# A change to a kernel

A Trainium2 kernel in Tile. Each change is traced through the code before it is run; then its result is given, and at the end why.

## The inputs

From the reference program:

~~~python
kernel_name = 'mk_xattn_ffn_d4_seqx_r4_b090d6'
~~~

The reference program's inputs, by name, type and shape:

~~~text
x: float32 [2, 1024, 256]
ctx_1024: float32 [2, 77, 256]
fside_Bx16xSxS2_0: float32 [2, 16, 1024, 77]
mask_Bx1xS2_ik0: int32 [2, 1, 77]
mask_Bx1xSxS2_bf0: bool [2, 1, 1024, 77]
L0_xattn_Wq: float32 [1024, 256]
L0_xattn_bq: float32 [1024]
L0_xattn_Wk: float32 [1024, 256]
L0_xattn_bk: float32 [1024]
L0_xattn_Wv: float32 [1024, 256]
L0_xattn_bv: float32 [1024]
L0_xattn_Wo: float32 [256, 1024]
L0_xattn_bo: float32 [256]
L0_ffn_W_in: float32 [256, 1024]
L0_ffn_b_in: float32 [1024]
L0_ffn_W_out: float32 [1024, 256]
L0_ffn_b_out: float32 [256]
L1_xattn_Wq: float32 [256, 256]
L1_xattn_Wk: float32 [256, 256]
L1_xattn_Wv: float32 [256, 256]
L1_xattn_Wo: float32 [256, 256]
L1_xattn_W1: float32 [1024, 256]
L1_xattn_b1: float32 [1024]
L1_xattn_W2: float32 [256, 1024]
L1_xattn_b2: float32 [256]
L1_xattn_g1: float32 [256]
L1_xattn_be1: float32 [256]
L1_xattn_g2: float32 [256]
L1_xattn_be2: float32 [256]
L1_ffn_ln1_g: float32 [256]
L1_ffn_ln1_b: float32 [256]
L1_ffn_w_qkv: float32 [256, 768]
L1_ffn_b_qkv: float32 [768]
L1_ffn_w_o: float32 [256, 256]
L1_ffn_b_o: float32 [256]
L1_ffn_ln2_g: float32 [256]
L1_ffn_ln2_b: float32 [256]
L1_ffn_gate_w: float32 [256, 8]
L1_ffn_gate_b: float32 [8]
L1_ffn_W1: float32 [8, 256, 1024]
L1_ffn_b1: float32 [8, 1024]
L1_ffn_W2: float32 [8, 1024, 256]
L1_ffn_b2: float32 [8, 256]
L2_ffn_Wg: float32 [256, 8]
L2_ffn_bg: float32 [8]
L2_ffn_W1: float32 [8, 256, 1024]
L2_ffn_b1: float32 [8, 1024]
L2_ffn_W2: float32 [8, 1024, 256]
L2_ffn_b2: float32 [8, 256]
L3_xattn_wq: float32 [256, 256]
L3_xattn_bq: float32 [256]
L3_xattn_wk: float32 [256, 256]
L3_xattn_bk: float32 [256]
L3_xattn_wv: float32 [256, 256]
L3_xattn_bv: float32 [256]
L3_xattn_wo: float32 [256, 256]
L3_xattn_bo: float32 [256]
L3_ffn_Wr: float32 [256, 8]
L3_ffn_br: float32 [8]
L3_ffn_W1: float32 [8, 256, 1024]
L3_ffn_W2: float32 [8, 1024, 256]
~~~

## The kernel

This version passes the check below. Parts that the changes do not touch are left out, as marked.

~~~python
import math
from contextlib import ExitStack, nullcontext
import concourse.bass as bass
import concourse.tile as tile
from concourse import bass_isa, mybir
from concourse.masks import make_identity
from concourse._compat import with_exitstack
F32 = mybir.dt.float32
F32R = mybir.dt.float32r
I32 = mybir.dt.int32
U8 = mybir.dt.uint8
U32 = mybir.dt.uint32
BF16 = mybir.dt.bfloat16
AF = mybir.ActivationFunctionType
ALU = mybir.AluOpType
AX = mybir.AxisListType
PSUM = bass.MemoryType.PSUM
DRAM = bass.MemoryType.DRAM
P = 128
B, S, D = 2, 1024, 256
SK = 77
T = B * S
NT = T // P
NB = 4
TB = T // NB
NC = D // P
FF = 1024
NF = FF // P
E = 8
FB = 256
ZW = D + E
ROWS = T + FB
EPS = 1e-5
MAGIC = 12582912.0
# ... lines 35 to 40 stand in the diff
        )
    def banks(stack, name, bufs, side="left"):
        pool = stack.enter_context(
            tc.tile_pool(name=name, bufs=bufs, side=side, space=PSUM, reuse_waits="tile")
        )
        def bank(what, *dims):
            ps = pool.tile([P, 512], F32, tag=name, name=what)[:, : math.prod(dims or (512,))]
            if len(dims) > 1:
                axes = "abc"[: len(dims)]
                ps = ps.rearrange(
                    f"p ({' '.join(axes)}) -> p {' '.join(axes)}", **dict(zip(axes, dims))
                )
            return ps
        return bank
    const = sbuf(ctx, "const")
    resid = sbuf(ctx, "resid")
    rowp = sbuf(ctx, "rows", 5)
    small = sbuf(ctx, "small", 2)
    mm = banks(ctx, "mm", 2, "right")
    x_sb = resid.tile([P, NT, D], F32, name="x_sb")
    z_all = resid.tile([P, NT, ZW], F32, name="z_all")
    z_sb = z_all[:, :, :D]
    def big(pool, name):
        w = pool.tile([P, 2 * FF], F32, tag="wbig", name="w_" + name)
        w = w.rearrange("p (c f) -> p c f", f=a[name].shape[-1])
        return w, nc.sync.dma_start(w, a[name].rearrange("(c p) f -> p c f", p=P))
    def mid(name, pool, **kw):
        k, n = a[name].shape
        w = pool.tile([P, k // P, n], F32, name="w_" + name, **kw)
        nc.sync.dma_start(w, a[name].rearrange("(c p) f -> p c f", p=P))
        return w
    def column(name):
        shape = list(a[name].shape)
        t = const.tile(shape, F32, name="c_" + name)
        nc.scalar.dma_start(t, a[name])
        return t
    def row(name, dtype=F32):
        n = a[name].shape[-1]
        t = rowp.tile([P, n], dtype, tag=f"row{n}", name="r_" + name)
        nc.scalar.dma_start(t, a[name].partition_broadcast(P))
        return t
    x_dram = a["x"].rearrange("(t p) d -> p t d", p=P)
    out_dram = out.rearrange("(t p) d -> p t d", p=P)
    ctxT = const.tile([P, NC, B * SK], F32, name="ctxT")
    nc.sync.dma_start(ctxT, a["ctxT"].rearrange("(c p) k -> p c k", p=P))
    ident = const.tile([P, P], F32, name="ident")
    make_identity(nc, ident)
    rank = const.tile([P, E], F32, name="rank")
    for e in range(E):
# ... lines 90 to 95 stand in the diff
        nc.scalar.copy(hi, src)
        nc.vector.tensor_sub(lo, src, f32(hi))
    def split_biased(hi, lo, src, bias):
        nc.scalar.activation(hi, src, AF.Identity, bias=bias)
        nc.vector.scalar_tensor_tensor(lo, src, bias, f32(hi), ALU.add, ALU.subtract)
    def split_tile(pool, src, name, **kw):
        w = pool.tile([P, 2] + list(src.shape[1:]), F32R, name=name, tag=name, **kw)
        split(w[:, 0], w[:, 1], src)
        return w
    def mm3(ps, pairs):
        steps = [m for (lh, ll), (rh, rl) in pairs for m in ((lh, rh), (lh, rl), (ll, rh))]
        for n, (l, r) in enumerate(steps):
            nc.tensor.matmul(ps, l, r, start=(n == 0), stop=(n == len(steps) - 1))
    def parts(w, *idx):
        return tuple(w[(slice(None), p) + idx] for p in range(2))
    def moments(src, tiles, tag="mv"):
        mv = small.tile([P, len(tiles), 2], F32, tag=tag, name="mv", bufs=4)
        for j, t in enumerate(tiles):
            st = small.tile([P, 6], F32, tag="st", name="st", bufs=4)
            nc.vector.bn_stats(st, src[:, t, :])
            nc.vector.bn_aggr(mv[:, j, :], st)
        return mv
    def rsqrt(v, tag="rstd"):
        n = v.shape[-1]
        y = small.tile([P, n], F32, tag=tag, name="rstd", bufs=4)
        u = small.tile([P, n], F32, tag=f"{tag}_u", name="rstd_u", bufs=4)
        nc.vector.tensor_scalar(
            y.bitcast(I32), v.bitcast(I32), -0.5, 1597463007.0, ALU.mult, ALU.add
        )
        for _ in range(3):
            nc.vector.tensor_mul(u, y, y)
            nc.vector.scalar_tensor_tensor(u, u, -0.5, v, ALU.mult, ALU.mult)
            nc.vector.scalar_tensor_tensor(y, u, 1.5, y, ALU.add, ALU.mult)
        return y
    def stats(src, tiles):
        mv = moments(src, tiles)
# ... lines 132 to 137 left out
        nc.vector.scalar_tensor_tensor(r, mv[:, :, 0], -1.0, rstd, ALU.mult, ALU.mult)
        return r
    def normalise(dst, src, t, j, st):
        mv, rstd = st
        nc.vector.tensor_scalar(
            dst, src[:, t, :], mv[:, j, 0:1], rstd[:, j : j + 1], ALU.subtract, ALU.mult
        )
    def flip(bank, src, evac):
        pss = [bank("ps_t") for _ in range(NC)]
        for j in range(4):
            for c, ps in enumerate(pss):
                nc.tensor.transpose(
                    ps[:, j * P : (j + 1) * P], src[:, j, c * P : (c + 1) * P], ident
                )
        for c, ps in enumerate(pss):
            evac(c, ps)
    def layernorm_T(i, src, bank, zb, dst, g=None, b=None, pool=None):
        st = stats(src, range(4 * i, 4 * i + 4))
        for j in range(4):
            normalise(zb[:, j, :], src, 4 * i + j, j, st)
        def evac(c, ps):
            if g is not None:
                t = pool.tile([P, TB], F32, tag="aff", name="aff", bufs=1)
                nc.vector.tensor_scalar(t, ps, g[:, c : c + 1], b[:, c : c + 1], ALU.mult, ALU.add)
                ps = t
            split(dst[:, 0, c], dst[:, 1, c], ps)
        flip(bank, zb, evac)
    def z_block(pool, bufs=1):
        return pool.tile([P, 2, NC, TB], F32R, tag="zT", name="zT", bufs=bufs)
    def z_rows(pool):
        return pool.tile([P, 4, D], F32, tag="zb", name="zb", bufs=2)
    def add_row(dst, r):
        for t in range(NT):
            nc.gpsimd.tensor_add(dst[:, t, :], dst[:, t, :], r)
    bout0 = row("L0_b_out")
    magic = const.tile([P, 2], F32, name="magic")
# ... lines 174 to 180 stand in the diff
    def scales(s, inv, amax, top):
        nc.vector.tensor_scalar(amax, amax, 1e-8, None, ALU.max)
        nc.vector.reciprocal(s, amax)
        nc.vector.tensor_scalar(s, s, top, None, ALU.mult)
        nc.vector.tensor_scalar(inv, amax, 1.0 / top, None, ALU.mult)
    def whole_amax(parts_):
        m = small.tile([P, 1], F32, tag="am1", name="am1")
        nc.vector.tensor_reduce(m, parts_, AX.X, ALU.max)
        diagonal = small.tile([P, P], F32, tag="diag", name="diag", bufs=1)
        nc.vector.tensor_scalar(diagonal, ident, m, None, ALU.mult)
        ps = bank("ps_am", P)
        nc.tensor.matmul(ps, ones_f, diagonal, start=True, stop=True)
        r = small.tile([P, 1], F32, tag="am2", name="am2")
        nc.vector.tensor_reduce(r, ps, AX.X, ALU.max)
        return r
    def rounding(dst, src, s):
        nc.scalar.activation(dst, src, AF.Identity, bias=magic[:, 0:1], scale=s)
    def rounded(dst, src):
        nc.scalar.activation(dst, src, AF.Identity, bias=magic[:, 1:2])
    ones_f = f0.tile([P, P], F32, name="ones_f")
    nc.vector.memset(ones_f, 1.0)
    zam = f0.tile([P, NT], F32, name="zam")
    wi = f0.tile([P, NF], F32, name="wi")
    oi = f0.tile([P, NF], F32, name="oi")
    with ExitStack() as att:
        l0 = sbuf(att, "l0")
        wbig = sbuf(att, "wbig0", 4)
        load_x(0)
        WkT, _ = big(wbig, "L0_WkT")
        WqN, _ = big(wbig, "L0_Wq")
        load_x(1)
        WvT, _ = big(wbig, "L0_WvT")
        WoT, _ = big(wbig, "L0_WoT")
        load_x(2)
        load_x(3)
        kT = l0.tile([P, NF, B * SK], F32, name="kT0")
        vT = l0.tile([P, NF, B * SK], F32, name="vT0")
        def project_context(dst, w, bias):
            for f in range(NF):
                ps = bank("ps_kv")
                for c in range(NC):
                    nc.tensor.matmul(
# ... lines 223 to 226 left out
                        stop=(c == NC - 1),
# ... lines 228 to 232 left out
        def attention_scores(b):
# ... lines 234 to 236 left out
            for h in range(2):
                zT = z_block(l0, 2)
                layernorm_T(2 * b + h, x_sb, bank, z_rows(l0), zT)
                sc.append(bank("sc0"))
                mm3(sc[h][:SK], [(parts(G, c, keys), parts(zT, c)) for c in range(NC)])
                nc.vector.tensor_reduce(mx2[:SK, h : h + 1], sc[h][:SK], AX.X, ALU.max)
            psb = bank("ps_bq")
# ... lines 244 to 275 left out
        def attention_values(b, pr, sm):
            keys = slice(b * SK, (b + 1) * SK)
            ps = bank("ps_vo")
# ... lines 279 to 285 left out
            for t in range(0, NT // B, 2):
                po = bank("po0", 2, D)
# ... lines 288 to 317 left out
        G = l0.tile([P, 2, NC, B * SK], F32R, name="G0")
        for c in range(NC):
            ps = bank("ps_g")
# ... lines 321 to 329 left out
        Win_fd, _ = big(wbig, "L0_W_inT")
# ... lines 331 to 343 left out
        Win = f0.tile([P, NC, FF], F32R, name="Win_q")
        for c in range(NC):
            for h in range(2):
                ps = bank("ps_w")
# ... lines 348 to 367 left out
    with ExitStack() as hidden0:
# ... lines 369 to 378 left out
        for i in range(NB):
            zT = h0.tile([P, 2, NC, TB], F32R, tag="cut", name="zT", bufs=2)
            def round_z(c, ps):
                t = h0.tile([P, TB], F32, tag="zr", name="zr")
                nc.vector.tensor_scalar(t, ps, xs, MAGIC, ALU.mult, ALU.add)
                rounded(zT[:, 0, c], t)
                nc.vector.scalar_tensor_tensor(
                    zT[:, 1, c], t, MAGIC, f32(zT[:, 0, c]), ALU.subtract, ALU.subtract
                )
            flip(bank, z_sb[:, 4 * i : 4 * i + 4, :], round_z)
            for f in range(NF):
                ps = bank("ps_h")
                for n in range(4):
                    nc.tensor.matmul(
                        ps,
                        Win[:, n // 2, f * P : (f + 1) * P],
                        zT[:, n % 2, n // 2, :],
# ... lines 396 to 398 left out
                nc.scalar.activation(
                    hT[:, f, i * TB : (i + 1) * TB],
# ... lines 401 to 405 left out
                if f % 4 == 3:
                    at = 2 * i + f // 4
                    nc.vector.tensor_reduce(
                        ham[:, at : at + 1],
                        hT[:, f - 3 : f + 1, i * TB : (i + 1) * TB],
# ... lines 411 to 418 left out
        for i in range(NB):
            blk = slice(i * TB, (i + 1) * TB)
            pos = [bank("ps_o", D) for _ in range(4)]
            for h in range(2):
# ... lines 423 to 429 left out
                hq = h0.tile([P, 2, 4, TB], F32R, tag="cut", name="hq", bufs=2)
# ... lines 431 to 450 left out
    l0_stack.close()
    NK = -(-8 * SK // P)
    key_rows = [min(P, 8 * SK - ch * P) for ch in range(NK)]
    class ContextAttention:
# ... lines 455 to 464 left out
        def keys(self):
            self.ks = self.pool.tile([P, 2, 2, B * SK], F32R, name="ks")
            for s in range(2):
                ps = mm("ps_k", B * SK)
                for c in range(NC):
                    nc.tensor.matmul(
# ... lines 471 to 474 left out
                        stop=(c == NC - 1),
# ... lines 476 to 481 left out
        def prepare(self, b):
            kD = self.pool.tile([P, 2, 2, 8, SK], F32R, tag="kD", name="kD", bufs=2)
            for s in range(2):
                for p in range(2):
                    nc.gpsimd.tensor_mul(
                        kD[:, s, p],
                        f32(self.ks[:, s, p, b * SK : (b + 1) * SK])
                        .unsqueeze(1)
                        .to_broadcast([P, 8, SK]),
                        head_mask.unsqueeze(2).to_broadcast([P, 8, SK]),
                    )
            vD = self.pool.tile([P, 2, NK, 8, 17], F32, tag="vD", name="vD", bufs=2)
            ctxR = self.pool.tile([P, NC, 8, SK], F32, tag="once", name="ctxR")
            with self.order():
                for c in range(NC):
                    nc.sync.dma_start(
                        ctxR[:, c],
                        a["ctxT"][c * P : (c + 1) * P, b * SK : (b + 1) * SK]
                        .unsqueeze(1)
                        .to_broadcast([P, 8, SK]),
                    )
            for ch, n in enumerate(key_rows):
                ps = mm("ps_v", D)
                for c in range(NC):
                    nc.tensor.matmul(
# ... lines 507 to 510 left out
                        stop=(c == NC - 1),
# ... lines 512 to 518 left out
                nc.gpsimd.tensor_mul(
                    vD[:n, :, ch, :, 0:16],
                    vb[:n].rearrange("p (s j d) -> p s j d", s=2, d=16),
                    mask.unsqueeze(1).unsqueeze(3).to_broadcast([n, 2, 8, 16]),
                )
                nc.gpsimd.tensor_copy(
                    vD[:n, :, ch, :, 16], mask.unsqueeze(1).to_broadcast([n, 2, 8])
                )
            self.kD[b], self.vD[b] = kD, vD
        def run(self, res, keep=None):
            with ExitStack() as stack:
                cw = sbuf(stack, "cw", 3)
                score_bank, weight_bank = banks(stack, "ca_s", 3), banks(stack, "ca_t", 2)
                out_bank = banks(stack, "ca_o", 1)
                wq, wo = (mid(f"{self.name}_{w}", cw, bufs=1) for w in ("wq", "wo"))
# ... lines 534 to 539 left out
                def queries(i):
                    zT = zTs.pop(i)
                    qT = cw.tile([P, 2, 2, TB], F32R, tag="qT", name="qTc", bufs=2)
                    for s in range(2):
                        ps = mm("ps_q")
                        mm3(
                            ps,
                            [
                                (parts(wqs, c, slice(s * P, (s + 1) * P)), parts(zT, c))
                                for c in range(NC)
# ... lines 550 to 556 left out
                def scores(t, s):
# ... lines 558 to 562 left out
                    for g in range(2):
                        sp = score_bank("ps_s", 4, SK)
# ... lines 565 to 572 left out
                    mx = cw.tile([P, 8, 1], F32, tag="mx", name="mx", bufs=6)
                    nc.vector.tensor_reduce(mx[:, :, 0], sc, AX.X, ALU.max)
                    nc.gpsimd.tensor_sub(sc, sc, mx.to_broadcast([P, 8, SK]))
                    nc.scalar.activation(sc, sc, AF.Exp, scale=self.scale)
                    scs[t, s] = sc
                def transposes(t, s):
                    flat = scs.pop((t, s)).rearrange("p j k -> p (j k)")
                    pT = cw.tile([P, NK, P], F32, tag="pT", name="pT", bufs=3)
                    for chs in (range(4), range(4, NK)):
                        tp = weight_bank("ps_pt", 4, P)
                        for ch in chs:
                            n = key_rows[ch]
                            nc.tensor.transpose(
                                tp[:n, ch % 4, :], flat[:, ch * P : ch * P + n], ident
                            )
                        n, m = key_rows[chs[-1]], len(chs)
                        copy = nc.scalar.copy if (s == 0) == (m == 4) else nc.vector.tensor_copy
                        copy(pT[:n, chs[0] : chs[0] + m], tp[:n, :m])
                    pTs[t, s] = pT
                def weigh(t, s):
                    pT = pTs.pop((t, s))
                    if s == 0:
                        pos[t] = out_bank("ps_av", 2, 8 * 17)
                    po = pos[t]
                    for ch, n in enumerate(key_rows):
                        nc.tensor.matmul(
                            po[:, s],
                            pT[:n, ch, :],
                            self.vD[t // (NT // B)][:n, s, ch].rearrange("p j d -> p (j d)"),
                            start=(ch == 0),
                            stop=(ch == NK - 1),
                        )
                    if s == 1:
                        po = pos.pop(t).rearrange("p s (j d) -> p s j d", d=17)
                        rs = cw.tile([P, 2, 8, 1], F32, tag="rs", name="rs")
                        nc.vector.reciprocal(rs, po[:, :, :, 16:17])
# ... lines 609 to 614 stand in the diff
                done = None
                for n in range(len(units) + 3):
                    if n < len(units):
                        t, s = units[n]
                        scores(t, s)
                        if n % 8 == 2 and t // 4 + 1 < NB:
                            normal(t // 4 + 1)
                        if n % 8 == 4 and t // 4 + 1 < NB:
                            queries(t // 4 + 1)
                        if n == 5 and 1 not in self.kD:
                            self.prepare(1)
                    if 2 <= n < len(units) + 2:
                        transposes(*units[n - 2])
                    if done is not None:
                        project_out(cw, done[1], wo, res, done[0])
                        done = None
                    if 3 <= n:
                        o = weigh(*units[n - 3])
                        if o is not None:
                            done = units[n - 3][0], o
                project_out(cw, done[1], wo, res, done[0])
    def project_out(pool, o, wo, res, t):
        tp = mm("ps_ot")
        for c in range(NC):
            nc.tensor.transpose(tp[:, c * P : (c + 1) * P], o[:, c * P : (c + 1) * P], ident)
        oT = pool.tile([P, D], F32, tag="oT", name="oT", bufs=2)
        nc.scalar.copy(oT, tp[:, :D])
        ps = mm("ps_wo")
        for c in range(NC):
            nc.tensor.matmul(
                ps[:, :D], oT[:, c * P : (c + 1) * P], wo[:, c, :], start=(c == 0), stop=(c == NC - 1)
            )
        nc.vector.tensor_add(res[:, t, :], ps[:, :D], res[:, t, :])
    class Hidden:
        def __init__(self, pool, hidden_bank, out_bank, act, copy=nc.vector.tensor_copy):
            self.pool, self.act, self.copy, self.last = pool, act, copy, None
            self.hidden_bank, self.out_bank = hidden_bank, out_bank
        def block(self, zT, w1, bias, w2, use, between=lambda n: None):
            hT = self.pool.tile([P, 2, NF, FB], F32R, tag="hT", name="hT")
            for f in range(0, NF, 2):
                ps = self.hidden_bank("ps_h", 2, FB)
                h = self.pool.tile([P, 2, FB], F32, tag="h", name="h32", bufs=2)
                for j in range(2):
                    mm3(
                        ps[:, j, :],
                        [
                            (parts(w1, c, slice((f + j) * P, (f + j + 1) * P)), zT(c))
                            for c in range(NC)
# ... lines 663 to 687 left out
    def wide(t):
        return t.to_broadcast([P, t.shape[1], E])
    class Gates:
        def __init__(self, pool, n):
            self.pool, self.n = pool, n
        def tile(self, name, last=E):
            return self.pool.tile([P, self.n, last], F32, tag=f"{name}{self.n}", name="g_" + name)
        def first_equal(self, values, to, name):
            sel, rk = self.tile(name), self.tile("rk", 1)
            nc.vector.tensor_tensor(sel, values, wide(to), ALU.is_equal)
            nc.vector.tensor_mul(sel, sel, rank.unsqueeze(1).to_broadcast([P, self.n, E]))
# ... lines 699 to 705 left out
    def expert_bias(pool, i, ew, b2):
        ewT = pool.tile([E, TB], F32, tag="ewT", name="ewT")
        ps = mm("ps_ew")
# ... lines 709 to 719 left out
    class Routes:
# ... lines 721 to 755 left out
        def count_blocks(self):
# ... lines 757 to 775 left out
            nc.vector.scalar_tensor_tensor(
# ... lines 777 to 779 left out
                base2.unsqueeze(1).to_broadcast([P, NT, E]),
# ... lines 781 to 788 left out
            nc.vector.tensor_tensor(
                past,
                upto[:, E:].unsqueeze(1).to_broadcast([P, most, E]),
                count[:, :most].unsqueeze(2).to_broadcast([P, most, E]),
# ... lines 793 to 801 left out
            nc.vector.tensor_tensor(
                self.is_expert,
                count[:, :E].unsqueeze(1).to_broadcast([P, most, E]),
                eb.unsqueeze(2).to_broadcast([P, most, E]),
# ... lines 806 to 810 left out
        def numbers(self, ps, n, name):
# ... lines 812 to 815 left out
            nc.vector.scalar_tensor_tensor(
# ... lines 817 to 819 left out
                nobody.unsqueeze(1).to_broadcast([P, n // 2, 2]),
# ... lines 821 to 828 left out
        def to_rows(self, e):
            hot = self.pool.tile([P, P, NT], BF16, tag="to_row", name="to_row", bufs=2)
            nc.vector.tensor_tensor(
                hot,
                counts,
                self.row[:, e, :].unsqueeze(1).to_broadcast([P, P, NT]),
# ... lines 835 to 837 left out
        def to_columns(self, col, e, at, n):
            most = max(2, 2 * self.more, 2 * (self.most - self.more))
            is_col = self.pool.tile([P, most, NT], BF16, tag="is_col", name="is_col")[:, :n]
            nc.vector.tensor_tensor(
                is_col,
                counts[:, at : at + n, :],
                col[:, e, :].unsqueeze(1).to_broadcast([P, n, NT]),
# ... lines 845 to 847 left out
            nc.vector.tensor_mul(what[:, 0], is_col, tiles.unsqueeze(1).to_broadcast([P, n, NT]))
            nc.vector.tensor_scalar(what[:, 1], is_col, number, None, ALU.mult)
            return what
        def gather(self, ps, to_row, what, start=True, stop=True):
# ... lines 852 to 877 left out
    def run_blocks(name, raw, routes, idx, begin, end, zd, acc, act, bias, final, first=None):
# ... lines 879 to 919 left out
        def prepare(n):
# ... lines 921 to 928 left out
            else:
                sel = pool.tile([P, 2, E], F32, tag="ew_sel", name="ew_sel")
                nc.vector.tensor_mul(
                    sel,
                    g[:, :, D:],
                    routes.is_expert[:, n - E, :].unsqueeze(1).to_broadcast([P, 2, E]),
                )
                nc.vector.tensor_reduce(b["ew"], sel, AX.X, ALU.add)
            ps = mm("ps_bt", NC, FB)
            for c in range(NC):
# ... lines 939 to 942 left out
            b["zT"] = pool.tile([P, 2, NC, FB], F32R, tag="bzT", name="bzT")
            split(b["zT"][:, 0], b["zT"][:, 1], ps)
# ... lines 945 to 966 left out
        with ExitStack() as stack:
            pool = sbuf(stack, name, 2)
            hid = Hidden(pool, banks(stack, name + "h", 3), banks(stack, name + "o", 2), act)
# ... lines 970 to 974 left out
            for n in range(begin, end):
                b = state[n]
                fetch2(n)
                if n + 2 < end:
                    fetch1(n + 2)
                def between(f, n=n):
                    if n == begin and first is not None:
                        first(f)
                    if f < 2 and n > begin:
                        split_part(n - 1, "w2", range(2 * f, 2 * f + 2), 1)
                        if f == 0 and final:
                            state[n - 1]["x"] = pool.tile([P, 2, D], F32, tag="x", name="x_b")
                            take(state[n - 1]["x"], acc, state[n - 1]["idx"])
                    if f >= 2 and n + 1 < end:
                        split_part(n + 1, "w1", range(2 * f - 4, 2 * f - 2), 2)
                        if f == 3:
                            prepare(n + 1)
                hid.block(
                    lambda c, b=b: parts(b["zT"], c),
                    b["w1"].rearrange("p s (c f) -> p s c f", c=NC),
                    b.get("bias"),
                    lambda b=b: b["w2"].rearrange("p s (f d) -> p s f d", f=NF),
                    use_of(n),
                    between,
                )
            split_part(end - 1, "w2", range(4), 1)
            if final:
                state[end - 1]["x"] = pool.tile([P, 2, D], F32, tag="x", name="x_b")
                take(state[end - 1]["x"], acc, state[end - 1]["idx"])
            hid.flush()
    dram = ctx.enter_context(tc.tile_pool(name="dram", bufs=1, space=DRAM))
    logits = const.tile([P, NT, E], F32, name="logits")
    ew = const.tile([P, NT, E], F32, name="ew")
    chosen = const.tile([P, NT, E], BF16, name="chosen")
    class Experts:
        def __init__(self, name, src, affine, gate, bias, more, most, choice):
            self.name, self.src, self.affine, self.bias = name, src, affine, bias
            self.gate_w, self.gate_b = gate
            self.more, self.most, self.choice = more, most, choice
# ... lines 1014 to 1025 stand in the diff
                if self.affine is None:
                    normalise(zb[:, j, :], self.src, 4 * i + j, j, st)
                else:
                    (mv, rstd), (g, b) = st, self.affine
                    zj = zb[:, j, :]
                    nc.vector.scalar_tensor_tensor(
                        zj, self.src[:, 4 * i + j, :], mv[:, j, 0:1], g, ALU.subtract, ALU.mult
                    )
                    nc.vector.scalar_tensor_tensor(
                        zj, zj, rstd[:, j : j + 1], b, ALU.mult, ALU.add
                    )
            nc.sync.dma_start(
                self.zd[i * TB : (i + 1) * TB, :D].rearrange("(t p) d -> p t d", p=P), zb
            )
            flip(bank, zb, lambda c, p: copies[c](zT[:, c], p))
            pl = bank("ps_lg", 4, E)
            for j in range(4):
                for c in range(NC):
                    nc.tensor.matmul(
                        pl[:, j],
                        zT[:, c, j * P : (j + 1) * P],
                        self.gate_w[:, c, :],
                        start=(c == 0),
                        stop=(c == NC - 1),
                    )
            nc.vector.tensor_add(
                logits[:, 4 * i : 4 * i + 4, :],
                pl,
                self.gate_b.unsqueeze(1).to_broadcast([P, 4, E]),
            )
        def choose(self, pool, begin, end):
            at = slice(4 * begin, 4 * end)
            self.choice(Gates(pool, 4 * (end - begin)), logits[:, at], ew[:, at], chosen[:, at])
            nc.sync.dma_start(
                self.zd[begin * TB : end * TB, D:].rearrange("(t p) e -> p t e", p=P), ew[:, at]
            )
        def run(self, b2, act, final=False):
            name, more, most, zd, acc = self.name, self.more, self.most, self.zd, self.acc
            def keep_x(pool, i):
                if b2 is not None:
                    expert_bias(pool, i, ew, b2)
                nc.scalar.dma_start(
                    acc[i * TB : (i + 1) * TB].rearrange("(t p) d -> p t d", p=P),
                    x_sb[:, 4 * i : 4 * i + 4, :],
                )
            with ExitStack() as stack:
                raw = sbuf(stack, name + "w", 4, "right")
                gates = sbuf(stack, name + "r")
                more_bank = banks(stack, name + "m", 1)
# ... lines 1075 to 1097 left out
                if not final:
                    for i in range(NB):
                        nc.sync.dma_start(
                            x_sb[:, 4 * i : 4 * i + 4, :],
                            acc[i * TB : (i + 1) * TB].rearrange("(t p) d -> p t d", p=P),
# ... lines 1103 to 1110 left out
    ca1 = ContextAttention(
        "L1x", sbuf(ca_stack, "ca1", 1, "right"), (None,) * 3, biases, score_bias, 1.0, last_load
# ... lines 1113 to 1121 left out
    w1 = f1w.tile([P, 2, NC, FF], F32R, name="w1s")
    w2 = f1w.tile([P, 2, NF, D], F32R, name="w2s")
    with ExitStack() as f1_raw:
        wraw = sbuf(f1_raw, "wbig1", 2)
        for w, name in ((w1, "L1x_W1T"), (w2, "L1x_W2T")):
            r, _ = big(wraw, name)
# ... lines 1128 to 1161 left out
    def norm_twice(pool, i, st, dst):
# ... lines 1163 to 1165 left out
        def evac(c, ps):
            t = pool.tile([P, TB], F32, tag="aff", name="aff2", bufs=1)
# ... lines 1168 to 1173 left out
    score_bank = banks(sa_stack, "sa_s", 3)
# ... lines 1175 to 1178 left out
    def stack_tiles(pool, n):
        Q = pool.tile([P, S], F32R, name=f"Q{n}")
        K = [pool.tile([P, S], F32R, name=f"K{n}{g}") for g in range(2)]
        for g in range(2):
            nc.gpsimd.memset(f32(K[g][:96]), 0.0)
            nc.vector.tensor_copy(K[g][96:P], ones_at[96:P, g : g + 1].to_broadcast([32, S]))
        return Q, K
    stacks = [stack_tiles(saw, n) for n in range(2)]
    def z_batch():
        return saw.tile([P, 2, NC, S], F32R, tag="zTb", name="zTb")
    def half(zT, i):
        return zT[:, :, :, (i % 2) * TB : (i % 2 + 1) * TB]
    def project_heads(zT, s):
        qk = []
        for w, bias in ((wq1, bq1), (wk1, bk1)):
            d = saw.tile([P, 2, S], F32R, tag="qk", name="qk", bufs=2)
            for h in range(2):
                ps = mm("ps_qk")
                cols = slice(h * 512, (h + 1) * 512)
                mm3(
                    ps,
                    [(parts(w, c, slice(s * P, (s + 1) * P)), parts(zT, c, cols)) for c in range(NC)],
# ... lines 1201 to 1207 left out
    class Pair:
# ... lines 1209 to 1219 left out
        def maxima(self, t):
            for h in range(2):
                for g in range(2):
                    ps = score_bank("ps_s1")
# ... lines 1224 to 1233 left out
        def put_maxima(self):
# ... lines 1235 to 1237 left out
            for h in range(2):
# ... lines 1239 to 1242 left out
                ps = score_bank("ps_nm")
# ... lines 1244 to 1260 left out
        def weigh(self, vf, h, k2, pT):
# ... lines 1262 to 1271 left out
                    stop=(k2 == 3),
                )
            if k2 < 3:
                return
            oT = sap.tile([P, 512], F32, tag="oT1", name="oT1")
            nc.scalar.copy(oT, po)
            tp = mm("ps_on", 4, 64)
            for j in range(4):
                nc.tensor.matmul(
                    tp[:, j], oT[:, j * P : (j + 1) * P], halves, start=True, stop=True
                )
            tp = tp.rearrange("p j (g d) -> p j g d", d=32)
            rs = sap.tile([P, 4, 2, 1], F32, tag="rs", name="rs1")
            nc.vector.reciprocal(rs, tp[:, :, :, 16:17])
            nc.vector.tensor_mul(
                o[:, 4 * h : 4 * h + 4, 32 * self.n : 32 * self.n + 32].rearrange(
                    "p j (g d) -> p j g d", d=16
                ),
                tp[:, :, :, 0:16],
                rs.to_broadcast([P, 4, 2, 16]),
            )
    with ExitStack() as stack:
        pool = sbuf(stack, "f1", 2)
        hid = Hidden(pool, banks(stack, "f1h", 2), banks(stack, "f1o", 1), AF.Gelu, nc.scalar.copy)
        def ffn_input(i):
            zT = z_block(pool)
            zb = pool.tile([P, 4, D], F32, tag="zb", name="zb", bufs=1)
            layernorm_T(i, z_sb, mm, zb, zT, g1, be1, pool)
            for t in range(4 * i, 4 * i + 4):
                nc.gpsimd.tensor_add(z_sb[:, t, :], z_sb[:, t, :], b2x)
            return zT
        def ffn(i, zT, between=lambda n: None):
            for h in range(2):
                def use(j, po, t=4 * i + 2 * h):
                    nc.vector.tensor_add(z_sb[:, t + j, :], po, z_sb[:, t + j, :])
                cols = slice(h * FB, (h + 1) * FB)
                hid.block(
# ... lines 1309 to 1314 stand in the diff
        zT2 = ffn_input(2)
        for i in range(2):
            norm_twice(pool, i, norm_and_add(i), half(zTb, i))
        qk = project_heads(zTb, 0)
        pairs = [Pair(n, qk) for n in range(2)]
        for i in range(2, 4):
            ffn(i, zT2 if i == 2 else ffn_input(3))
        for t in range(8):
            pairs[0].maxima(t)
        pairs[0].put_maxima()
    f1_stack.close()
    weight_bank, heads_bank = banks(sa_left, "sa_w", 2), banks(sa_left, "sa_o", 1)
    sap = sbuf(sa_left, "sap")
    stacks += [stack_tiles(sap, n) for n in (2, 3)]
    halves = sap.tile([P, P // 2], F32, name="halves")
    nc.vector.tensor_add(halves, ident[:, : P // 2], ident[:, P // 2 :])
    o = sap.tile([P, 8, D], F32, name="os1")
    wo1 = split_tile(sap, mid("L1f_wo", saw, tag="once"), "wo1s")
    def value_tile():
        vf = sap.tile([P, 8, 16 * 17 + 15], F32, tag="vs", name="vs", bufs=2)
        nc.gpsimd.memset(vf, 1.0)
        return vf
    def values(vf, zT, t):
        ps = mm("ps_v1", D)
        toks = slice(t * P, (t + 1) * P)
        mm3(ps, [(parts(zT, c, toks), parts(wv1, c)) for c in range(NC)])
        nc.vector.tensor_add(
            vf[:, t, : 16 * 17].rearrange("p (h d) -> p h d", d=17)[:, :, 0:16],
            ps.rearrange("p (h d) -> p h d", d=16),
            bv1.rearrange("p (h d) -> p h d", d=16),
        )
    gb, bb = row("L1f_ln2_g"), row("L1f_ln2_b")
    def two_largest(g, lg, ew, chosen):
        m1 = g.row_max(lg, "m1")
        s1 = g.first_equal(lg, m1, "s1")
        rest = g.tile("rest")
        nc.vector.scalar_tensor_tensor(rest, s1, -3.0e38, lg, ALU.mult, ALU.add)
# ... lines 1352 to 1364 left out
    def project(i, bank):
        oT = saw.tile([P, 2, S], F32R, tag="qk", name="oT", bufs=2)
        oT = oT.rearrange("p s (c t) -> p s c t", c=NC)
        flip(
            bank, o[:, 4 * (i % 2) : 4 * (i % 2) + 4], lambda c, ps: split(oT[:, 0, c], oT[:, 1, c], ps)
        )
        for j in range(4):
            t = 4 * i + j
            ps = bank("ps_wo", D)
            mm3(ps, [(parts(oT, c, slice(j * P, (j + 1) * P)), parts(wo1, c)) for c in range(NC)])
# ... lines 1375 to 1384 left out
    turns += [(n, i) for h in range(2) for n in (N - 2, N - 1) for i in range(4 * h, 4 * h + 4)]
    for n, i in turns:
        if i == 0 and n + 3 < N:
            pairs.append(Pair(n + 3, qk))
        if n == 8 and i == 0:
            vf = vf2
        step = pairs[n].weights(vf, i // 4, i % 4)
        if late is not None:
            late()
        late = step
        while ahead < min(8 * N, 8 + 2 + LEAD * (8 * n + i + 1)) :
            pairs[ahead // 8].maxima(ahead % 8)
            ahead += 1
            if ahead % 8 == 0:
                pairs[ahead // 8 - 1].put_maxima()
        if n in (0, 4, 8) and i == 2:
            qk = project_heads(zTb, (n // 4 + 1) % 2)
        if n in (0, 1) and i == 4:
            st[2 + n] = norm_and_add(2 + n)
        if n in (2, 3) and i == 0:
            if n == 2:
                zTb = z_batch()
            norm_twice(sap, n, st[n], half(zTb, n))
        if n == 5:
            if i == 0:
                vf2 = value_tile()
            values(vf2, zTb, i)
        if (n, i) == (8, 1):
            project(0, mm)
            project(1, mm)
        if n == 9 and i == 5:
            ex1.start(sap)
        if n in (10, 11) and i == 3:
            ex1.block(sap, n - 10)
        if (n, i) == (N - 2, 5):
            project(2, score_bank)
        if (n, i) == (N - 1, 4):
# ... lines 1422 to 1427 stand in the diff
    sa_left.close()
    sa_stack.close()
    routing = sbuf(ctx, "routing", 1, "right")
    route = routing.tile([P, 2 * P + NT + 3], F32, name="route")
    nc.sync.dma_start(route, a["route"])
    before = routing.tile([P, P], BF16, name="before")
    nc.vector.tensor_copy(before, route[:, :P])
    ones = routing.tile([P, P], BF16, name="ones")
    nc.vector.memset(ones, 1.0)
    count = route[:, P : 2 * P]
    counts = routing.tile([P, P, NT], BF16, name="counts")
    nc.gpsimd.tensor_copy(counts, count.unsqueeze(2).to_broadcast([P, P, NT]))
    tiles = routing.tile([P, NT], BF16, name="tiles")
    nc.vector.tensor_copy(tiles, route[:, 2 * P : 2 * P + NT])
    number = route[:, 2 * P + NT : 2 * P + NT + 1]
    nobody = route[:, 2 * P + NT + 1 : 2 * P + NT + 3]
    ex1.run(b21, AF.Relu)
    gb2 = row("L2f_bg")
    gw2, b22 = column("L2f_Wg"), column("L2f_b2")
    def above_half(g, lg, ew, chosen):
        nc.vector.tensor_scalar(ew, lg, 0.0, None, ALU.is_gt)
        nc.vector.tensor_copy(chosen, ew)
        nc.scalar.activation(lg, lg, AF.Sigmoid)
        nc.vector.tensor_mul(ew, ew, lg)
    ex2 = Experts("L2f", x_sb, None, (gw2, gb2), True, 29, 56, above_half)
    mask_i = row("mask_ik", I32)
    negk = const.tile([P, B * SK], F32, name="negk")
    nc.vector.tensor_copy(negk, mask_i)
# ... lines 1456 to 1462 stand in the diff
        def normal(i):
            st = stats(x_sb, range(4 * i, 4 * i + 4))
            shift_ = shift(st)
            zb = z_rows(pool)
            for j in range(4):
                nc.scalar.activation(
                    zb[:, j, :],
                    x_sb[:, 4 * i + j, :],
                    AF.Identity,
                    bias=shift_[:, j : j + 1],
                    scale=st[1][:, j : j + 1],
                )
            zT = pool.tile([P, NC, TB], F32, tag="zT", name="zT2")
            flip(bank, zb, lambda c, p: nc.scalar.copy(zT[:, c], p))
            return zT
        def weights(i, zT):
            keys = slice(i // (NB // B) * SK, (i // (NB // B) + 1) * SK)
            ps = bank("ps_s", 4, SK)
            for j in range(4):
                for c in range(NC):
                    nc.tensor.matmul(
                        ps[:, j],
                        zT[:, c, j * P : (j + 1) * P],
                        ctxT[:, c, keys],
                        start=(c == 0),
                        stop=(c == NC - 1),
                    )
            sc = pool.tile([P, 4, SK], F32, tag="sc", name="sc2")
            nc.vector.scalar_tensor_tensor(
                sc,
                ps,
                1.0 / 16.0,
                negk[:, keys].unsqueeze(1).to_broadcast([P, 4, SK]),
                ALU.mult,
                ALU.add,
            )
# ... lines 1499 to 1511 left out
        def weigh(i, sc, rs):
            tp = bank("ps_t2", 4, P)
# ... lines 1514 to 1517 left out
            for j in range(4):
                t = 4 * i + j
                po = bank("ps_o2", D)
# ... lines 1521 to 1527 left out
        for n in range(NB + 3):
# ... lines 1529 to 1534 left out
            if 3 <= n:
                ex2.block(pool, n - 3, bank)
# ... lines 1537 to 1540 left out
    bq3, bk3 = column("L3x_bq"), column("L3x_bk")
    bv3, bo3 = row("L3x_bv"), row("L3x_bo")
    neg_c = const.tile([P, 1], F32, name="neg_c")
    nc.vector.memset(neg_c, -4e9)
    def masks(pool, t):
        mb = pool.tile([P, SK], U8, tag="mb", name="mb")
        nc.gpsimd.dma_start(mb, a["mask_bf"][t * P : (t + 1) * P])
        return mb
    def score_masked(sc, ps, side, h):
        nc.scalar.copy(sc, ps)
        nc.vector.copy_predicated(
            sc,
            side.unsqueeze(1).to_broadcast([P, 4, SK]),
            neg_c.unsqueeze(1).to_broadcast([P, 4, SK]),
        )
    ca_stack = ExitStack()
    ca3 = ContextAttention(
        "L3x", sbuf(ca_stack, "ca3", 1, "right"), (bq3, bk3, bv3), masks, score_masked, 0.25
    )
    ca3.keys()
    for b in range(B):
        ca3.prepare(b)
    ca3.run(x_sb)
    ca_stack.close()
    add_row(x_sb, bo3)
    gw3, gb3 = column("L3f_Wr"), row("L3f_br")
    def largest(g, lg, ew, chosen):
        m1 = g.row_max(lg, "m1")
        for t in (lg, m1):
            nc.vector.tensor_scalar(t, t, -87.0, None, ALU.max)
            nc.scalar.activation(t, t, AF.Exp, scale=-1.0)
            nc.vector.tensor_scalar(t, t, 1.0, None, ALU.add)
            nc.vector.reciprocal(t, t)
        s1 = g.first_equal(lg, m1, "s1")
        nc.vector.tensor_copy(chosen, s1)
        nc.vector.tensor_mul(ew, s1, wide(m1))
# ... lines 1577 to 1583 stand in the diff
            if i == 2:
                ex3.choose(pool, 0, 3)
        ex3.choose(pool, 3, 4)
    ex3.run(None, AF.Gelu, final=True)
def _constants():
    import numpy as np
    ones_at = np.zeros((P, 4), np.float32)
    for at in range(4):
        ones_at[96 + 2 * at : 98 + 2 * at, at] = 1
    head_mask = np.zeros((P, 8), np.float32)
    head_mask[np.arange(P), np.arange(P) // 16] = 1
    key_mask = np.zeros((5 * P, 8), np.float32)
    key_mask[np.arange(8 * SK), np.arange(8 * SK) // SK] = 1
    before = np.triu(np.ones((P, P), np.float32), 1)
    count = np.broadcast_to(np.arange(1, P + 1, dtype=np.float32), (P, P))
    tiles = np.broadcast_to(np.arange(NT, dtype=np.float32), (P, NT))
    nobody = np.arange(P, dtype=np.float32)[:, None] + T + 1 + np.array([0, P], np.float32)
    return {
        "route": np.concatenate([before, count, tiles, count.T[:, :1], nobody], axis=1),
        "ones_at": ones_at,
        "head_mask": head_mask,
        "key_mask": key_mask.reshape(5, P, 8).transpose(1, 0, 2),
    }
def _layout(i):
    import numpy as np
    i = {k: np.asarray(v) for k, v in i.items()}
    def part(v):
        return v.reshape(-1, P).T
    def line(v):
        return v.reshape(1, -1)
    def chunks(w):
        return w.reshape(2, P, -1).transpose(1, 0, 2)
    def first_layer(w, b=None):
        w = w.reshape(E, 2, P, FF).transpose(0, 2, 1, 3).reshape(E, P, 2 * FF)
        if b is not None:
            w = np.concatenate([w, b.reshape(E, NF, P).transpose(0, 2, 1)], axis=2)
        return w.reshape(E * P, -1)
# ... lines 1621 to 1706 left out
~~~

## The check

Each version is built for the chip and then run in the instruction-level simulator with its race detector on. The run must end, and the outputs must be finite and agree with the reference within bounds. A version can fail by a data race, a semaphore race, a deadlock, NaN or inf, wrong values, a read of memory that it has not written, or a refusal by the build. The simulator fills memory that was never written with NaN and refuses most reads of bytes that still belong to an earlier tile. Tile gives a tile its slot at its first write; tiles of one tag take their slots in the order in which the code first writes them, while other ready work may be reordered; a deadlock over slots is found when the kernel is built.

## Change 1, to the kernel above

~~~diff
--- before.py
+++ after.py
@@ -35,6 +35,7 @@
 @with_exitstack
 def tile_layers(ctx: ExitStack, tc: tile.TileContext, a, out: bass.AP):
     nc = tc.nc
+    WARM = {"0": 0, "L1x": 0, "f": 0, "t": 120, "2": 200, "L3x": 0, "g": 0}
     def sbuf(stack, name, bufs=1, side="left"):
         return stack.enter_context(
             tc.tile_pool(name=name, bufs=bufs, side=side, reuse_waits="tile")
@@ -90,6 +91,16 @@
         nc.vector.memset(rank[:, e : e + 1], float(E - e))
     head_mask, key_mask = column("head_mask"), column("key_mask")
     bq0, bk0, bv0, bin0 = (column(f"L0_{n}") for n in ("bq", "bk", "bv", "b_in"))
+    blank = const.tile([P, P], BF16, name="blank")
+    nc.vector.memset(blank, 0.0)
+    def keep_warm(bank, n):
+        if not n: return
+        ps = bank("ps_warm", 4, P)
+        with tc.high_priority(-100000):
+            for _ in range(n):
+                nc.tensor.matmul(
+                    ps, blank, blank.unsqueeze(1).to_broadcast([P, 4, P]), start=True, stop=True
+                )
     def f32(ap):
         return ap.bitcast(F32)
     def split(hi, lo, src):
@@ -174,7 +185,8 @@
     nc.vector.memset(magic[:, 0:1], MAGIC)
     nc.vector.memset(magic[:, 1:2], -MAGIC)
     l0_stack = ExitStack()
-    bank = banks(l0_stack, "l0ps", 6)
+    bank = banks(l0_stack, "l0ps", 5)
+    keep_warm(banks(l0_stack, "l0w", 1), WARM["0"])
     f0 = sbuf(l0_stack, "f0")
     def load_x(i):
         nc.sync.dma_start(x_sb[:, 4 * i : 4 * i + 4, :], x_dram[:, 4 * i : 4 * i + 4, :])
@@ -609,6 +621,7 @@
                         o = cw.tile([P, 2, 8, 16], F32, tag="o", name="oc")
                         nc.vector.tensor_mul(o, po[:, :, :, 0:16], rs.to_broadcast([P, 2, 8, 16]))
                         return o.rearrange("p s j d -> p (s j d)")
+                keep_warm(score_bank, WARM[self.name])
                 normal(0)
                 queries(0)
                 units = [(t, s) for t in range(NT) for s in range(2)]
@@ -1014,12 +1027,14 @@
             self.zd = dram.tile([ROWS, ZW], F32, name=name + "_zd")
             self.acc = dram.tile([ROWS, D], F32, name=name + "_acc")
         def start(self, pool):
-            zero = pool.tile([P, 2, ZW], F32, name="zero")
+            zero = pool.tile([P, NC * TB], F32, tag="gT", name="zero", bufs=1)[:, : 2 * ZW]
+            zero = zero.rearrange("p (h d) -> p h d", h=2)
             nc.gpsimd.memset(zero, 0.0)
             nc.scalar.dma_start(self.zd[T:].rearrange("(h p) d -> p h d", p=P), zero)
             nc.scalar.dma_start(self.acc[T:].rearrange("(h p) d -> p h d", p=P), zero[:, :, :D])
         def block(self, pool, i, bank=mm, copies=(nc.scalar.copy, nc.scalar.copy)):
-            zT = pool.tile([P, NC, TB], F32, tag="gT", name="gT", bufs=1)
+            zT = pool.tile([P, NC * TB], F32, tag="gT", name="gT", bufs=1)
+            zT = zT.rearrange("p (c t) -> p c t", c=NC)
             zb = z_sb[:, 4 * i : 4 * i + 4, :]
             st = stats(self.src, range(4 * i, 4 * i + 4))
             for j in range(4):
@@ -1309,6 +1324,7 @@
                     lambda c: parts(zT, c, cols), w1, b1x, lambda: w2, use, lambda n: between(4 * h + n)
                 )
             hid.flush()
+        keep_warm(score_bank, WARM["f"])
         zTb = z_batch()
         for i in range(2):
             ffn(i, ffn_input(i))
@@ -1422,6 +1438,7 @@
             ex1.block(sap, 2, score_bank)
             ex1.choose(sap, 0, 3)
     late()
+    keep_warm(score_bank, WARM["t"])
     project(3, score_bank)
     ex1.block(sap, 3, score_bank, (nc.scalar.copy, nc.vector.tensor_copy))
     ex1.choose(sap, 3, 4)
@@ -1456,7 +1473,8 @@
     nc.vector.tensor_scalar(negk, negk, -1e9, None, ALU.mult)
     with ExitStack() as stack:
         pool = sbuf(stack, "l2", 2)
-        bank = banks(stack, "l2ps", 6)
+        bank = banks(stack, "l2ps", 5)
+        keep_warm(banks(stack, "l2w", 1), WARM["2"])
         ex2.start(pool)
         ctx_sb = pool.tile([SK, B, D], F32, bufs=1, name="ctx_sb")
         nc.sync.dma_start(ctx_sb, a["ctx"].rearrange("b k d -> k b d"))
@@ -1577,7 +1595,8 @@
     ex3 = Experts("L3f", x_sb, None, (gw3, gb3), False, 4, 7, largest)
     with ExitStack() as stack:
         pool = sbuf(stack, "gate3")
-        bank = banks(stack, "gate3ps", 6)
+        bank = banks(stack, "gate3ps", 5)
+        keep_warm(banks(stack, "g3w", 1), WARM["g"])
         ex3.start(pool)
         for i in range(NB):
             ex3.block(pool, i, bank)
~~~

### Trace

1. The hunks, in order.
 - `WARM`: a dict of counts. Only `"t": 120` and `"2": 200` are nonzero.
 - `blank`: a const tile [128,128] BF16, 256 B per partition. `keep_warm` takes a [P,4,P] PSUM tile and writes it n times with matmuls.
 - L0: `l0ps` goes from 6 to 5 banks, and a new pool `l0w` has bufs=1.
 - `run` of ContextAttention: a call with `WARM[self.name]`.
 - `Experts.start`: `zero` moves to tag `gT`, bufs=1, shape [P,1024], sliced to 528. `block`: `zT` gets the flat shape, then a rearrange.
 - f1: a call with `WARM["f"]`. Tail after `late()`: 120 matmuls in `score_bank`.
 - L2: `l2ps` from 6 to 5, `l2w` 1, 200 matmuls. Gate 3: `gate3ps` from 6 to 5, `g3w` 1, count 0.

2. Names. The keys used are "0", `self.name` ("L1x" or "L3x"), "f", "t", "2" and "g", and all six kinds are in `WARM`. `keep_warm` is defined before the L0 banks and after `const`. Its first line, `if not n: return`, stands before `bank("ps_warm", 4, P)`, so a zero count takes no tile. `score_bank` at the f1 and tail calls is the outer `banks(sa_stack, "sa_s", 3)`, assigned before f1. Inside `run` it is the local one, assigned before the call.

3. Operands of the new matmul. `blank` is the stationary operand: K=128, M=128, BF16 in SBUF. The moving operand is `blank.unsqueeze(1).to_broadcast([P, 4, P])`, 128 partitions by 512 columns with a zero step in a later dim and partitions from dim 0. The output is [128, 4, 128] F32, 512 × 4 = 2048 B, exactly one bank. The Trainium skill's PSUM page limits one matmul to one bank and 512 fp32 columns, which this meets. Both operands are BF16. `nc.vector.memset(blank, 0.0)` writes all 256 B before the first read, and Tile orders the read after it. The products are 0, so no NaN arises.

4. Do the start flags hurt another group? Each warm matmul has `start=True`, which clears written-bits over its whole bank. The question is whether another accumulation is open in that bank. `pool.tile([P, 512], F32, ...)` takes a full bank per tile, so the warm tile owns the bank alone and no other group loses bits. Nothing reads `ps_warm`. Its 120 or 200 writes are all TensorE writes at one tile position, in queue order. The next holder of that bank gets it only after the release, which depends on all accessors.

5. PSUM totals. `mm` holds 2 on the right throughout. L0: 2+5 = 7, since `l0w` takes no tile at a zero count. L2: 2+5+1 = 8. Gate 3: 2+5 = 7, since `g3w` takes no tile at a zero count. The self-attention tail still has mm 2, sa_s 3, sa_w 2, sa_o 1 = 8, with no new pool. All fit the 8 banks.

6. Are five banks enough in L0? In `attention_scores`, trip h=0: `flip` holds 2 at once, then `sc[0]` takes 1. Trip h=1: `sc[0]` plus 2 for flip = 3, then `sc[1]` after those are evacuated. Then `ps_bq` makes 3 live. If the scores of b=1 were taken while both tiles of b=0 still lived, the peak would be 2+1+2 = 5, and at `ps_bq` 4+1 = 5, which still fits. In the second product, `pos = [bank("ps_o", D) for _ in range(4)]` holds 4 over both h, which leaves one. The hidden loop uses one `ps_h` at a time plus flip's 2. The order of the attention calls and the body of the last loop are left out, so the printed peak is 5 at most.

7. Five banks in L2: `flip` 2, `ps_s` 1, `ps_t2` 1, `ps_o2` 1, and `ps_lg` 1 in `ex2.block`. The stages pass SBUF tiles (`zT`, `sc`, `rs`) rather than banks, and only flip holds two banks at once. `ps_t2` is evacuated in lines left out; even if it lived beside `ps_o2`, that is 2. Gate 3: flip 2, then `ps_lg` 1. None exceeds 5.

8. Low priority and slots in the tail. `high_priority(-100000)` covers only the matmuls. Can the `ps_warm` tile block `project(3, score_bank)`? Its first write precedes later `sa_s` tiles in code order, so the first `ps_t` waits for one warm matmul. That matmul needs only `blank` and a free `sa_s` slot. `late()` stands before it, and earlier score tiles drain through their own readers, none of which needs a later tile. While warm matmuls remain, 2 slots are left: `flip` needs 2, `ps_wo` and `ps_lg` 1 each. Should a later tile take the warm slot, the wait is for PE matmuls with no further inputs. There is no cycle.

9. End of the stacks. `sa_stack.close()` and the L2 stack's close release banks whose warm writes may be scheduled late. Later pools wait for those writes, which themselves depend on `blank` and an already held bank only. At about 216 ns each, 200 take some 43 µs, so they end. The sign and exact handling of the priority argument are not printed; if it merely orders, no dependency changes.

10. `zero` under tag `gT`. Elements: NC*TB = 1024, and 2*ZW = 528, split h=2 into d=264 = ZW. `memset` fills all 528 elements that the two DMAs read; `zero[:, :, :D]` lies within them. Columns 528 to 1023 are never read. At (9,5) `ex1.start(sap)` writes it, and the first `ex1.block(sap, 0)` comes at (10,3), so `zero` is first in the tag. With bufs=1, `gT` of block 0 waits for both scalar-queue DMAs to complete. Could ACT hold the copy into `gT` ahead of those DMAs? They depend only on the memset and fresh DRAM tiles, and the slot is not granted to `gT` before the release, so the DMAs issue first. The same holds for `ex2.start(pool)` and `ex3.start(pool)`.

11. `zT` after the rearrange: c=2, t=512. `zT[:, c]` is [P,512], and `zT[:, c, j * P : (j + 1) * P]` is as before. All 1024 columns are written by the two evacuations before `ps_lg` reads. The byte size stays 4096.

12. SBUF. +256 B everywhere from `blank`; in `sap`, `l2` and `gate3` the separate `zero` tile (2112 B per buffer, twice in `l2`) goes, a net saving. Phases without `start`, such as L0, f1 and the context attentions, grow by 256 B. A full total cannot be formed from the printed lines.

13. Empty pools `l0w` and `g3w` hold no tile; nothing printed makes that illegal.

14. Weighing: no race, stale read or wrong value was found. The riskiest new access is the `zero` tile sharing the single `gT` slot, closed by the code order of `start` before `block` and the release after both DMAs. What remains is build risk: 256 B in a tight phase, an unused pool, or the negative priority. The forecast is that it passes.

Verdict before the run: it passes the check (chance of passing: 85 in 100).

### Result

The version passed the check.

## Why change 1 passed

A near version was refused by the build:

~~~text
ValueError: Not enough space for pool "sap" with 86.25 kb per partition, max_allocated=0 in MemoryType.SB. There was 85.25 kb per partition left
  Pool allocated at kernel.py:40
  line 1719, in kernel: tile_layers(tc, args, out)
~~~

From that version to this one:

~~~diff
--- before.py
+++ after.py
@@ -92,12 +92,14 @@
     head_mask, key_mask = column("head_mask"), column("key_mask")
     bq0, bk0, bv0, bin0 = (column(f"L0_{n}") for n in ("bq", "bk", "bv", "b_in"))
-    blank = const.tile([P, 512], BF16, name="blank")
+    blank = const.tile([P, P], BF16, name="blank")
     nc.vector.memset(blank, 0.0)
     def keep_warm(bank, n):
         if not n: return
-        ps = bank("ps_warm")
+        ps = bank("ps_warm", 4, P)
         with tc.high_priority(-100000):
             for _ in range(n):
-                nc.tensor.matmul(ps, blank[:, :P], blank, start=True, stop=True)
+                nc.tensor.matmul(
+                    ps, blank, blank.unsqueeze(1).to_broadcast([P, 4, P]), start=True, stop=True
+                )
     def f32(ap):
         return ap.bitcast(F32)
@@ -1026,10 +1028,12 @@
             self.acc = dram.tile([ROWS, D], F32, name=name + "_acc")
         def start(self, pool):
-            zero = pool.tile([P, 2, ZW], F32, name="zero")
+            zero = pool.tile([P, NC * TB], F32, tag="gT", name="zero", bufs=1)[:, : 2 * ZW]
+            zero = zero.rearrange("p (h d) -> p h d", h=2)
             nc.gpsimd.memset(zero, 0.0)
             nc.scalar.dma_start(self.zd[T:].rearrange("(h p) d -> p h d", p=P), zero)
             nc.scalar.dma_start(self.acc[T:].rearrange("(h p) d -> p h d", p=P), zero[:, :, :D])
         def block(self, pool, i, bank=mm, copies=(nc.scalar.copy, nc.scalar.copy)):
-            zT = pool.tile([P, NC, TB], F32, tag="gT", name="gT", bufs=1)
+            zT = pool.tile([P, NC * TB], F32, tag="gT", name="gT", bufs=1)
+            zT = zT.rearrange("p (c t) -> p c t", c=NC)
             zb = z_sb[:, 4 * i : 4 * i + 4, :]
             st = stats(self.src, range(4 * i, 4 * i + 4))
~~~

The easiest place to break was SBUF space in `sap`. The near version's build refused it: the pool needed 86.25 kb and 85.25 kb was left, 1 kb short.

Two lines differ in size. `blank` went from `[P, 512]` BF16, 1024 B, to `[P, P]`, 256 B, which frees 768 B: less than the shortfall. `zero` was its own tile, 2 × 264 × 4 = 2112 B, and now takes `tag="gT"`, whose 4096 B slot `block` needs anyway. Taking kb as 1024 B, `sap` falls to about 84.19 against 86.0 left (either change alone: not run).

Before the warm-up, 85.25 + 1 gives 86.25 left for 86.25, so the old layout had almost no slack and even a 256 B `blank` would likely not fit beside a separate `zero`. The message gives the limit; the code gives the sizes.

The sharing is sound because `ex1.start(sap)` is traced before the first `ex1.block`, and Tile gives the single `gT` slot to `zT` only after both `nc.scalar.dma_start` reads of `zero` are done. The 2 × ZW = 528 elements fit in NC × TB = 1024.

The broadcast moving operand replaces the wide `blank`: 4 × 128 = 512 columns, one PSUM bank, from partitions in dim 0 alone.

On a chip. No chip run of this version is shown, and a pass in the simulator leaves that open.

The trace in hindsight. The forecast was right. Steps 10 and 12 decided it: the shared `gT` slot is ordered, and the separate 2112 B tile goes away in `sap` for 256 B of `blank`. Step 12 did not form the total, so the near-zero slack in `sap` was not seen and the saving was treated as a side effect, though it is what lets the pool fit. Step 6 leaned on an attention order and loop bodies that are left out. The pass settles the doubts of step 14: the 256 B in tight phases, the unused `l0w` and `g3w` pools, and the negative priority all build and run in the simulator.

To carry over. When a change adds a constant tile that lives through the whole kernel, weigh its bytes against the tightest later pool, and when a tile moves into another's single-slot tag to pay for it, check its size and that its last readers come before the next tile's first write.
